# A change to a kernel

A Trainium2 kernel in raw Bass. Each change is traced through the code before it is run; then its result is given, and at the end why.

## The inputs

From the reference program:

~~~python
kernel_name = 'mk_recurrent_d1_jaxref_r4_1a1044'
_drawn_inputs = setup_inputs
def setup_inputs(seed: int=0):
    np.random.seed(seed)
    _w = jnp.asarray
    def _L0_attn_setup():
        import jax, jax.numpy as jnp
        import numpy as np
        BASE_THETA = 0.5
        K_DOP = 0.2
        K_NOR = 0.15
        K_SERO = 0.1
        DIM = 256
        key = jax.random.key(seed)
        ks = jax.random.split(key, 9)
        scale = 1.0 / np.sqrt(DIM)
        x = jax.random.normal(ks[0], (2, 512, DIM), dtype=jnp.float32)
        Wq = jax.random.normal(ks[1], (DIM, DIM), dtype=jnp.float32) * scale
        bq = jnp.zeros((DIM,), dtype=jnp.float32)
        Wk = jax.random.normal(ks[2], (DIM, DIM), dtype=jnp.float32) * scale
        bk = jnp.zeros((DIM,), dtype=jnp.float32)
        Wv = jax.random.normal(ks[3], (DIM, DIM), dtype=jnp.float32) * scale
        bv = jnp.zeros((DIM,), dtype=jnp.float32)
        Wo = jax.random.normal(ks[4], (DIM, DIM), dtype=jnp.float32) * scale
        bo = jnp.zeros((DIM,), dtype=jnp.float32)
        return {'x': x, 'Wq': Wq, 'bq': bq, 'Wk': Wk, 'bk': bk, 'Wv': Wv, 'bv': bv, 'Wo': Wo, 'bo': bo}
    _L0_attn_in = _L0_attn_setup()
    def _L0_ffn_setup():
        import jax, jax.numpy as jnp
        import numpy as np
        B, S, D, E, H = (4, 512, 256, 8, 1024)
        key = jax.random.key(seed)
        ks = jax.random.split(key, 7)
        scale_d = 1.0 / np.sqrt(D)
        scale_h = 1.0 / np.sqrt(H)
        return {'x': jax.random.normal(ks[0], (B, S, D), dtype=jnp.float32), 'Wr': jax.random.uniform(ks[1], (D, E), jnp.float32, -scale_d, scale_d), 'br': jnp.zeros((E,), jnp.float32), 'W1': jax.random.uniform(ks[2], (E, D, H), jnp.float32, -scale_d, scale_d), 'b1': jax.random.uniform(ks[3], (E, H), jnp.float32, -scale_d, scale_d), 'W2': jax.random.uniform(ks[4], (E, H, D), jnp.float32, -scale_h, scale_h), 'b2': jax.random.uniform(ks[5], (E, D), jnp.float32, -scale_h, scale_h)}
    _L0_ffn_in = _L0_ffn_setup()
    _d = {'L0_attn_x': _L0_attn_in['x'], 'L0_attn_Wq': _L0_attn_in['Wq'], 'L0_attn_bq': _L0_attn_in['bq'], 'L0_attn_Wk': _L0_attn_in['Wk'], 'L0_attn_bk': _L0_attn_in['bk'], 'L0_attn_Wv': _L0_attn_in['Wv'], 'L0_attn_bv': _L0_attn_in['bv'], 'L0_attn_Wo': _L0_attn_in['Wo'], 'L0_attn_bo': _L0_attn_in['bo'], 'L0_ffn_Wr': _L0_ffn_in['Wr'], 'L0_ffn_br': _L0_ffn_in['br'], 'L0_ffn_W1': _L0_ffn_in['W1'], 'L0_ffn_b1': _L0_ffn_in['b1'], 'L0_ffn_W2': _L0_ffn_in['W2'], 'L0_ffn_b2': _L0_ffn_in['b2']}
    _x0 = _d['L0_attn_x']
    _d['L0_attn_x'] = jax.random.normal(jax.random.fold_in(jax.random.key(seed), 1), (4, 1024, 256), dtype=_x0.dtype)
    del _x0
    return _d
def setup_inputs(seed=0):
    import zlib
    import numpy as np
    out = dict(_drawn_inputs(seed))
    spreads = {'L0_attn_bq': (0.0, 0.8),
     'L0_attn_bk': (0.0, 0.8),
     'L0_attn_bv': (0.0, 0.8),
     'L0_attn_bo': (0.0, 0.8),
     'L0_ffn_br': (0.0, 0.612)}
    factors = {'L0_attn_Wq': 4.104,
     'L0_attn_Wk': 3.927,
     'L0_attn_Wv': 3.808,
     'L0_attn_Wo': 3.193,
     'L0_ffn_Wr': 3.069,
     'L0_ffn_W1': 3.018,
     'L0_ffn_b1': 8.0,
     'L0_ffn_W2': 2.841,
     'L0_ffn_b2': 8.0}
    for name, (base, spread) in spreads.items():
        noise = np.random.default_rng([zlib.crc32(name.encode()), seed]).standard_normal(out[name].shape)
        drawn = base * np.exp(spread * noise) if base else spread * noise
        out[name] = jnp.asarray(drawn.astype(out[name].dtype))
    for name, factor in factors.items():
        out[name] = (out[name] * factor).astype(out[name].dtype)
    return out
~~~

## The kernel

This version passes the check below. Parts that the changes do not touch are left out, as marked.

~~~python
from contextlib import ExitStack
import concourse.bass as bass
from concourse import mybir
P = 128
F32 = mybir.dt.float32
F32R = mybir.dt.float32r
I32 = mybir.dt.int32
ALU = mybir.AluOpType
ACT = mybir.ActivationFunctionType
X = mybir.AxisListType.X
LN_EPS = 1e-5
BASE_THETA, K_SIGMOID, K_TANH, K_RELU = 0.5, 0.2, 0.15, 0.1
def block_attention_moe(nc, x, Wq, bq, Wk, bk, Wv, bv, Wo, bo, Wr, br, W1, b1, W2, b2, out):
# ... lines 14 to 37 left out
    with ExitStack() as ctx:
# ... lines 39 to 46 left out
        before = sb("before", [P, P])
# ... lines 48 to 76 left out
        passing_xT = sb("passing_xT", [P, DC, S])
# ... lines 78 to 438 left out
        def _(act):
# ... lines 440 to 451 left out
            def normalize(tiles):
                for i in tiles:
                    last = nc.scalar.activation(xn_all[:, i, :], xn_all[:, i, :], ACT.Identity,
                                                scale=rstd[:, i:i + 1], bias=shift[:, i:i + 1])
                last.then_inc(xn_act, 1)
            def keep_turned(i, q):
                act.wait_ge(turned, i * 4 + q + 1)
                if i == 1 and q == 0:
                    act.wait_ge(kept_out, 16)
                    act.wait_ge(logits_done, 2)
                kept = passing_xT if i < 2 else own_xT
                nc.scalar.activation(kept[:, q % 2, (q // 2) * HALF:(q // 2 + 1) * HALF], ps[:, TURN_BANKS[q], :],
                                     ACT.Copy).then_inc(turned_kept, 1)
            def high_u(b, q):
                act.wait_ge(u_done, b * 4 + q + 1)
                m, h, bank = u_job(b, q)
                nc.scalar.activation(u_hi[place_of_batch(b)][:, m, h * HALF:(h + 1) * HALF], ps[:, bank, :], ACT.Identity,
                                     bias=r_col[:, m:m + 1]).then_inc(u_high, 1)
            def high_v(b, q):
                act.wait_ge(v_done, b * 4 + q + 1)
                nc.scalar.activation(v_hi[place_of_batch(b)][:, 2 * q:2 * q + 2, 0:D], pair_of(ps[:, V_BANKS[b][q], :]), ACT.Copy
                                     ).then_inc(v_high, 1)
            def high_xT(b, chunks=range(DC)):
                if b > 1:
                    act.wait_ge(kept_in, 16 * (b - 1))
                else:
                    act.wait_ge(turned_kept, 12)
                if b == 1:
                    act.wait_ge(scores_done, TPB * 2)
                elif b == 3:
                    act.wait_ge(scores_done, 2 * TPB * 2)
                for k in chunks:
                    nc.scalar.activation(xnT_hi[place_of_batch(b)][:, k, :], own_xT[:, k, :], ACT.Copy
                                         ).then_inc(lnT_hi, 1)
            def high_w1(landed, par, raw, pieces):
                act.wait_ge(landed[0], landed[1] * 16)
                for cols in HIDDEN_HALVES[pieces]:
                    nc.scalar.activation(w1_hi[par][:, :, cols], raw[:, :, cols], ACT.Copy).then_inc(w1_high, 1)
            def high_w2(landed, par, raw, pieces):
                act.wait_ge(landed[0], landed[1] * 16)
                for piece in halves(raw)[pieces]:
                    nc.scalar.activation(w2_hi[par][:, piece, :], raw[:, piece, :], ACT.Copy).then_inc(w2_high, 1)
            both = slice(0, 2)
            def acts(n, h, beside=None):
                j = n % TPB
                bank, cols = ps[:, S_BANK + 2 * (j % 2) + h, :], slice(h * HALF, (h + 1) * HALF)
                act.wait_ge(scores_done, n * 2 + h + 1)
                nc.scalar.activation(theta[:, j % 2, cols], bank, ACT.Tanh, bias=c_half[:, n:n + 1], scale=0.5)
                nc.scalar.activation(tanh_s[:, cols], bank, ACT.Tanh, bias=c_all[:, n:n + 1]).then_inc(tanhs_done, 1)
                if beside:
                    beside()
                nc.scalar.activation(relu_s[:, cols], bank, ACT.Relu, bias=c_all[:, n:n + 1], scale=KR
                                     ).then_inc(acts_done, 1)
            def exps(n):
                j = n % TPB
                act.wait_ge(theta_done, n + 1)
                for h in range(2):
                    part = theta[:, j % 2, h * HALF:(h + 1) * HALF]
                    nc.scalar.activation(part, part, ACT.Exp, bias=neg_max[:, j % 2, 1:2], scale=-1.0,
                                         accum_out=exp_sums[:, h:h + 1] if n == NT - 1 else None).then_inc(exp_done, 1)
            def transposed_high_0(n):
                act.wait_ge(pT_done, n * 2 + 1)
                nc.scalar.activation(pT_hi[n % 2][:, 0:TPB // 2, :], blocks_of(pT_bank(n, 0)), ACT.Copy
                                     ).then_inc(pT_hi0, 1)
            def transposed_high(n):
                if n in ROUTING and n != NT - 2:
                    transposed_high_0(n)
                act.wait_ge(pT_done, n * 2 + 2)
                nc.scalar.activation(pT_hi[n % 2][:, TPB // 2:, :], blocks_of(pT_bank(n, 1)), ACT.Copy
                                     ).then_inc(pT_hi1, 1)
            def high_M(m):
                act.wait_ge(M_done, m + 1)
                nc.scalar.activation(M_hi[:, m, :], ps[:, M_BANK + m, 0:D], ACT.Copy).then_inc(M_high, 1)
            def high_xT_0(q):
                act.wait_ge(lnT_done, q + 1)
                nc.scalar.activation(xnT_hi[0][:, q % 2, (q // 2) * HALF:(q // 2 + 1) * HALF], ps[:, q, :],
                                     ACT.Copy).then_inc(lnT_hi, 1)
            square_root(0, slice(0, 4))
            act.wait_ge(scales_ready, 1)
            normalize(range(1))
# ... lines 532 to 539 stand in the diff
                high_xT_0(q)
            act.wait_ge(r_ready, 1)
            for q in range(2):
                high_u(0, q)
            nc.scalar.activation(bv_wide[:, :, :], bias_cols[:, BV:BV + DC].rearrange("p (c n) -> p c n", n=1
                                                                                      ).to_broadcast([P, DC, P]),
                                 ACT.Copy).then_inc(bv_ready, 1)
            act.wait_ge(woT_done, 1)
            nc.scalar.activation(woT[:, :, :], ps[:, 7, :].rearrange("p (c f) -> p c f", c=DC), ACT.Copy
                                 ).then_inc(woT_kept, 1)
            act.wait_ge(key_kept, 1)
            for g in range(4):
                nc.scalar.activation(spread_w[:, :, g * SPREAD:g * SPREAD + SM], small_w[:, :, 0:SM], ACT.Copy
                                     ).then_inc(spread_ready, 1)
            for q in range(2, 4):
                high_u(0, q)
            square_root(2, slice(3 * TPB, 4 * TPB))
            nc.scalar.activation(warm[:, 1:2], zeros[:, 0:1], ACT.Exp)
            act.wait_ge(c_ready, 1)
            acts(0, 0)
            act.wait_ge(G_done, 1)
            nc.scalar.activation(G_hi[:, :, :], pair_of(ps[:, 7, :]), ACT.Copy).then_inc(G_high, 1)
            acts(0, 1)
            for q in range(2):
                keep_turned(0, q)
            exps(0)
            for q in range(2, 4):
                keep_turned(0, q)
            for h in range(2):
                acts(1, h)
            nc.scalar.activation(warm[:, 2:3], zeros[:, 0:1], ACT.Sqrt)
            square_root(3, slice(TPB, 3 * TPB))
            transposed_high(0)
            nc.scalar.activation(warm[:, 3:4], zeros[:, 0:1], ACT.Exp)
            for q in range(2):
                high_v(0, q)
            exps(1)
            for q in range(2, 4):
                high_v(0, q)
            for n in range(1, TPB):
                if n + 1 < TPB:
                    for h in range(2):
                        if n < 3:
                            for q in KEPT_ORDER[h]:
                                keep_turned(n, q)
                        acts(n + 1, h)
                        if n + 2 == TPB and h == 0:
                            transposed_high(n)
                    if n == 1:
                        high_w1((w1_in[1], 1), 0, w1_raw_odd, both)
                    if n == 2:
                        high_w2((w2_in[1], 1), 0, w2_raw_odd, both)
                    if n + 2 < TPB:
                        transposed_high(n)
                    else:
                        high_xT(1)
                    exps(n + 1)
                else:
                    transposed_high(n)
            for q in range(4):
                high_u(1, q)
            for q in range(4):
                high_v(1, q)
            def row_high(u):
                act.wait_ge(rowT_done, u + 1)
                nc.scalar.activation(rowT_h[:, :, :], ps[:, ROW_BANK, :].rearrange("p (c n) -> p c n", c=DC),
                                     ACT.Copy).then_inc(rowT_hi, 1)
            def gelus(u, par):
                for j in range(4):
                    act.wait_ge(hid_done, u * 4 + j + 1)
                    act.wait_ge(hidT_ready, u * 4 + j + 1)
                    for c in range(2):
                        last = nc.scalar.activation(
                            hid[:, j % 2, c * UNIT:(c + 1) * UNIT], ps[:, HID_BANK + j, c * UNIT:(c + 1) * UNIT],
                            ACT.Gelu, bias=b1_now[:, par, 2 * j + c:2 * j + c + 1])
                    last.then_inc(gelu_done, 1)
                act.sem_inc(act_kept, 3)
            def gelus_half(u, par, beside=None):
                act.wait_ge(hid_done, u * 4 + 1)
                act.wait_ge(hidT_ready, u * 4 + 1)
                nc.scalar.activation(hid[:, 0, :], ps[:, HID_BANK, :], ACT.Copy).then_inc(act_kept, 1)
                if beside:
                    beside()
# ... lines 623 to 650 left out
            def units_of(e, u0, full, u1):
# ... lines 652 to 658 left out
                with act.Else():
                    gelus_half(u0, par, beside=lambda: high_w1(w1_landed, other, raw[0], slice(0, 1)))
# ... lines 661 to 721 left out
            with act.If(full_7 < last_u + 1):
                gelus_half(last_u, 1, beside=first_job)
# ... lines 724 to 729 left out
            for n in range(TPB + 1, NT):
                if n + 1 < NT:
                    acts(n + 1, 0)
                    acts(n + 1, 1, beside=(lambda: transposed_high_0(NT - 2)) if n == NT - 2 else None)
# ... lines 734 to 1143 left out
        def _(dve):
# ... lines 1145 to 1194 left out
            def thetas(n, halves=range(2), beside=None):
                j = n % TPB
                for h in halves:
# ... lines 1198 to 1201 left out
                    if beside and h:
                        beside()
# ... lines 1204 to 1221 left out
            def finish(n):
                dve.wait_ge(pv_done, n + 1)
                bank = o_bank(n)
                v.reciprocal(rden[:, n % 2:n % 2 + 1], bank[:, D:D + 1]).then_inc(rden_ready, 1)
                dve.wait_ge(rden_ready, n + 1)
                if n < TPB:
                    dve.wait_ge(kept_out, 16 * 2)
                    half = half_0[:, n, :]
                else:
                    if n >= TPB + 2:
                        dve.wait_ge(scaled, place[n - 2] + 1)
                    half = half_s[:, n % 2, :]
                v.scalar_tensor_tensor(half, bank[:, 0:D], rden[:, n % 2:n % 2 + 1], attn_const[:, :],
                                       ALU.mult, ALU.add).then_inc(half_s_ready, 1)
            def twos(at):
                v.memset(v_hi[at][:, :, D:D + 1].bitcast(F32), 2.0)
                v.memset(v_hi[at][:, :, D + 1:VW].bitcast(F32), 0.0)
                v.memset(v_lo[at][:, :, D:VW].bitcast(F32), 0.0)
            v.memset(ones[:, :], 1.0)
            twos(0)
            v.memset(onehot[:, :, 0:1].bitcast(F32), 0.0)
            v.memset(keep_scan[:, :, :], 1.0)
            v.memset(spread_w[:, :, :], 0.0)
            v.memset(R_parts[:, :, :].bitcast(F32), 0.0)
            step(v.memset(small_w[:, :, E + 1:PAD], 0.0))
            step(v.memset(keep_scan[:, :, 0:1], 0.0))
            def normalize(tiles):
                for i in tiles:
                    last = v.tensor_scalar(xn_all[:, i, :], xn_all[:, i, :], rstd[:, i:i + 1], shift[:, i:i + 1],
                                           ALU.mult, ALU.add)
                last.then_inc(xn_dve, 1)
            def low_M(m):
                dve.wait_ge(M_high, m + 1)
                v.tensor_tensor(M_lo[:, m, :], ps[:, M_BANK + m, 0:D], M_hi[:, m, :].bitcast(F32), ALU.subtract
                                ).then_inc(M_ready, 1)
            dve.wait_ge(x0_in[0], 16)
            step(row_statistics(range(4)))
            variances(0, 4)
            scales(0, 0, 4)
            dve.wait_ge(scales_ready, 1)
            normalize(range(1, 3))
            dve.wait_ge(biasT_done, 1)
            v.tensor_copy(bias_cols[:, :], ps[:, 6, BIAS_COL:BIAS_COL + 3 * DC]).then_inc(bias_kept, 1)
            dve.wait_ge(x0_in[1], 16)
            step(row_statistics(range(4, TPB)))
            variances(4, TPB)
            for m in range(DC):
                low_M(m)
            scales(1, 4, TPB)
            for q in range(2):
                low_xT_0(q)
            dve.wait_ge(r_done, 1)
            v.tensor_copy(r_col[:, :], padded(ps[:, 6, R_COL:R_COL + DC * PAD])[:, :, 0]).then_inc(r_ready, 1)
            dve.wait_ge(router_in, 16 * 2)
            dve.wait_ge(key_done, 1)
            v.tensor_copy(small_w[:, :, E], padded(ps[:, 7, KEY_COL:KEY_COL + DC * PAD])[:, :, 0]).then_inc(key_kept, 1)
            dve.wait_ge(key_kept, 1)
            spread = R_parts[:, :, :].rearrange("p c (g n) -> p c g n", n=SPREAD)
            table = small_w[:, :, 0:SM].rearrange("p c (a n) -> p c a n", a=1).to_broadcast([P, DC, 4, SM])
            step(v.tensor_copy(spread[:, :, :, 0:SM], table))
            v.tensor_tensor(spread[:, :, :, SM:2 * SM], table, spread[:, :, :, 0:SM].bitcast(F32),
                            ALU.subtract).then_inc(R_ready, 1)
            for q in range(2, 4):
                low_xT_0(q)
            for q in range(2):
                low_u(0, q)
            dve.wait_ge(pairs_in, 16 * 2)
            v.tensor_tensor_reduce(out=bq_all[:, :], in0=bq_all[:, :], in1=bk_all[:, :], scale=1.0, scalar=0.0,
                                   op0=ALU.mult, op1=ALU.add, accum_out=kappa[:, :])
            dve.wait_ge(x_in[3], 16)
            step(row_statistics(range(3 * TPB, 4 * TPB)))
            variances(3 * TPB, 4 * TPB)
            tiles = slice(0, TPB)
            dve.wait_ge(logits_done, 1)
            step(v.transpose(logits_t[:, :, :].rearrange("p i n -> p (i n)"), ps[:, 6, 0:TPB * 32]))
            step(v.tensor_scalar(c_all[:, tiles], logits_t[:, :, E], kappa[:, 0:1], None, ALU.add))
            step(v.tensor_tensor(c_all[:, tiles], logits_t[:, :, SM + E], c_all[:, tiles], ALU.add))
            v.tensor_scalar(c_half[:, tiles], c_all[:, tiles], 0.5, None, ALU.mult).then_inc(c_ready, 1)
            scales(2, 3 * TPB, 4 * TPB)
            for q in range(2, 4):
                low_u(0, q)
            over_rows = lambda n: br_all[:, :].rearrange("p (a e) -> p a e", a=1).to_broadcast([P, n, E])
            def take_logits(tiles, source):
                count = tiles.stop - tiles.start
                step(v.tensor_tensor(by_token(logits[:, :, tiles]), source[:, :, 0:E], over_rows(count), ALU.add))
            def assign(b):
                now, after = slice(b * TPB, (b + 1) * TPB), slice(b * TPB + 1, (b + 1) * TPB + 1)
                step(v.tensor_reduce(best[:, now], by_token(logits[:, :, now]), X, ALU.max))
                step(v.tensor_tensor(tagged[:, :, now], logits[:, :, now], over_experts(best[:, now], TPB), ALU.is_ge))
                step(v.scalar_tensor_tensor(tagged[:, :, now], tagged[:, :, now], float(-E), expert_key[:, :, now],
                                            ALU.mult, ALU.add))
                step(v.tensor_reduce(tag_all[:, now], by_token(tagged[:, :, now]), X, ALU.min))
                step(v.tensor_tensor(onehot[:, :, after], tagged[:, :, now], over_experts(tag_all[:, now], TPB),
                                     ALU.is_equal))
            def take_turned(i):
                b = TURNED[i]
                dve.wait_ge(logits_done, 2 + i)
                now = slice(b * TPB, (b + 1) * TPB)
                v.transpose(logits_t[:, :, :].rearrange("p i n -> p (i n)"), ps[:, 7, 0:TPB * 32]).then_inc(logits_taken, 1)
                dve.wait_ge(logits_taken, i + 1)
                score_offsets(now, logits_t[:, :, E])
                take_logits(now, logits_t)
            dve.wait_ge(x_in[2], 16)
            row_statistics(range(2 * TPB, 2 * TPB + 2))
            thetas(0, [0])
            row_statistics(range(2 * TPB + 2, 2 * TPB + 4))
            dve.wait_ge(G_high, 1)
            v.tensor_tensor(G_lo[:, :, :], pair_of(ps[:, 7, :]), G_hi[:, :, :].bitcast(F32), ALU.subtract
                            ).then_inc(G_ready, 1)
            take_logits(slice(0, TPB), logits_t)
            step(v.tensor_tensor(by_token(logits[:, :, 0:TPB]), by_token(logits[:, :, 0:TPB]),
                                 logits_t[:, :, SM:SM + E], ALU.add))
            dve.wait_ge(mixed, 2)
            thetas(0, [1])
            dve.wait_ge(const_done, 1)
            dve.wait_ge(bo_halved, 1)
            v.scalar_tensor_tensor(attn_const[:, :], ps[:, PT_BANK, 0:D], 0.5, bo_all[:, :], ALU.mult, ALU.add
                                   ).then_inc(const_kept, 1)
            row_statistics(range(2 * TPB + 4, 3 * TPB))
            dve.wait_ge(x_in[1], 16)
            step(row_statistics(range(TPB, 2 * TPB)))
            variances(TPB, 3 * TPB)
            thetas(1, [0])
            scales(3, TPB, 3 * TPB)
            dve.wait_ge(mixed, 5)
            thetas(1, [1])
            transposed_parts(0)
            for q in range(2):
                low_v(0, q)
            take_turned(0)
            for q in range(2, 4):
                low_v(0, q)
            dve.wait_ge(masks_ready, 3)
            assign(0)
            v.tensor_copy(ones_r[:, :], ones[:, :])
# ... lines 1357 to 1364 stand in the diff
            transposed_parts(2)
            finish(1)
            take_turned(2)
            assign(TURNED[2])
            v.tensor_tensor_scan(flat(running), flat(keep_scan), flat(onehot).bitcast(F32), 0.0, ALU.mult, ALU.add
                                 ).then_inc(onehot_ready, 1)
            thetas(4)
            transposed_parts(3)
            finish(2)
            dve.wait_ge(ranks_done, 1)
            counts = ps[:, 7, E * NT:E * NT + E]
            v.tensor_scalar(units_i[:, 2, :], counts, float(P - 1), None, ALU.add)
            step(v.tensor_scalar(units_i[:, 0, :], counts, float(UNIT - 1), None, ALU.add))
            v.tensor_scalar(units_i[:, 3, :], units_i[:, 2, :], 8, None, ALU.arith_shift_right)
            step(v.tensor_scalar(units_i[:, 1, :], units_i[:, 0, :], 8, None, ALU.arith_shift_right))
            step(v.tensor_scalar(units_f[:, 0, :], units_i[:, 1, :], 1.0, None, ALU.max))
            step(v.tensor_tensor_scan(units_f[:, 1, :], ones[:, 0:E], units_f[:, 0, :], 0.0, ALU.mult, ALU.add))
            v.memset(first_unit[:, 0:1], 0)
            v.tensor_copy(first_unit[:, 1:E + 1], units_f[:, 1, :])
            for i in range(2):
                v.tensor_scalar(last_unit[:, i:i + 1], units_f[:, 1, E - 1:E], -1.0 - i, None, ALU.add)
            step(v.tensor_tensor(units_f[:, 2, :], units_f[:, 1, :], units_f[:, 0, :], ALU.subtract))
            v.tensor_tensor(full_end[:, :], units_f[:, 2, :], units_i[:, 3, :], ALU.add)
            slots = logits
            step(v.scalar_tensor_tensor(slots[:, :, :], over_tiles(units_f[:, 2, :], NT), float(UNIT),
                                        ps[:, 7, 0:E * NT].rearrange("p (e i) -> p e i", e=E), ALU.mult, ALU.add))
            step(v.tensor_tensor(slots[:, :, :], slots[:, :, :], onehot[:, :, 1:].bitcast(F32), ALU.mult))
            step(v.tensor_reduce(slot_f[:, :], by_token(slots[:, :, :]), X, ALU.add))
            step(v.tensor_copy(slot_g[:, :], slot_f[:, :]))
            step(v.tensor_scalar(column_i[:, :], slot_g[:, :], 7, None, ALU.arith_shift_right))
            v.tensor_scalar(column[:, :], column_i[:, :], 1.0, None, ALU.mult).then_inc(slot_g_ready, 1)
            v.scalar_tensor_tensor(lane[:, :], column_i[:, :], float(-P), slot_g[:, :], ALU.mult, ALU.add
                                   ).then_inc(lanes_ready, 1)
            def lanes(pieces):
                for q in pieces:
                    some = slice(q * TPB, (q + 1) * TPB)
                    v.tensor_tensor(
                        at_lane[:, some, :],
                        lane[:, some].rearrange("p (i a) -> p i a", a=1).to_broadcast([P, TPB, P]),
                        lane_id[:, :].rearrange("p (a c) -> p a c", a=1).to_broadcast([P, TPB, P]), ALU.is_equal
                    ).then_inc(at_lane_ready, 1)
            thetas(5)
            transposed_parts(4)
            finish(3)
            thetas(6)
            transposed_parts(5)
            dve.wait_ge(masks_ready, 6)
            dve.wait_ge(turned, 3 * 4)
            dve.wait_ge(xn_out, 16 * B)
            dve.wait_ge(lanes_ready, 1)
            finish(4)
            lanes(range(0, 3))
            transposed_parts(6)
            thetas(7)
            finish(5)
            low_xT(1)
            lanes(range(3, 4))
            transposed_parts(7)
            finish(6)
            for q in range(4):
                low_u(1, q)
            dve.wait_ge(tokens_placed, 1)
            v.tensor_copy(b1_cols[:, :], ps[:, 7, B1_COL:B1_COL + E * HC])
            v.tensor_copy(sorted_token[:, :], ps[:, 7, 0:COLUMNS]).then_inc(tokens_ready, 1)
            finish(TPB - 1)
            for q in range(4):
                low_v(1, q)
            def row_low(u):
                dve.wait_ge(rowT_hi, u + 1)
                v.tensor_tensor(rowT_l[:, :, :], ps[:, ROW_BANK, :].rearrange("p (c n) -> p c n", c=DC),
                                rowT_h[:, :, :].bitcast(F32), ALU.subtract).then_inc(rowT_ready, 1)
            def hidden_parts(u):
                for j in range(4):
                    now = slice(2 * j, 2 * j + 2)
                    gelu = hid[:, j % 2, :].rearrange("p (c n) -> p c n", c=2)
                    dve.wait_ge(gelu_done, u * 4 + j + 1)
                    v.tensor_copy(hidT_h[:, now, :], gelu).then_inc(hidT_copied, 1)
                    dve.wait_ge(hidT_copied, u * 4 + j + 1)
                    v.tensor_tensor(hidT_l[:, now, :], gelu, hidT_h[:, now, :].bitcast(F32), ALU.subtract
                                    ).then_inc(hidT_ready, 1)
                dve.sem_inc(dve_kept, 2)
            def low_w1(e, other, i):
                raw, cols = [w1_raw_even, w1_raw_odd][other], HIDDEN_HALVES[i]
                dve.wait_ge(w1_high, e * 2 + i + 3)
                v.tensor_tensor(w1_lo[other][:, :, cols], raw[:, :, cols],
                                w1_hi[other][:, :, cols].bitcast(F32), ALU.subtract).then_inc(w1_split, 1)
# ... lines 1451 to 1458 stand in the diff
                    if c == 0:
                        dve.wait_ge(act_kept, u * 3 + 2)
                    else:
                        dve.wait_ge(gelu_done, u * 4 + 1)
                    v.tensor_copy(hidT_h[:, now, 0:P], first[:, now, :]).then_inc(hidT_copied, 1)
                    dve.wait_ge(hidT_copied, u * 4 + c + 1)
                    v.tensor_tensor(hidT_l[:, now, 0:P], first[:, now, :], hidT_h[:, now, 0:P].bitcast(F32), ALU.subtract
                                    ).then_inc(hidT_ready if c else dve_kept, 1)
                for s in range(1, 4):
                    now = slice(2 * s, 2 * s + 2)
                    gelu = half_gelus(s)
                    dve.wait_ge(gelu_done, u * 4 + s + 1)
                    if s == 1:
                        v.tensor_copy(hidT_h[:, now, 0:P], gelu).then_inc(hidT_copied, 1)
# ... lines 1473 to 1478 stand in the diff
                v.tensor_tensor(y_sb[:, :, :], pair_of(ps[:, Y_BANK, :]),
                                b2_all[par][:, :].rearrange("p (a d) -> p a d", a=1).to_broadcast([P, 2, D]), ALU.add
                                ).then_inc(y_biased, 1)
            def gate_product():
                v.scalar_tensor_tensor(g_sb[:, :, :], g_sb[:, :, :], 1.0, y_sb[:, :, :], ALU.add, ALU.mult
                                       ).then_inc(g_ready, 1)
            def gated(u):
                wait_apart(dve, y_tanh, u + 1)
                gate_product()
            def first_unit_of(u, full, e, par):
                other = 1 - par
                with dve.If(u < full):
                    hidden_parts(u)
                    row_low(u + 1)
                    low_w1(e, other, 0)
                with dve.Else():
                    parts_half(u, beside=lambda: low_w1(e, other, 0))
                    row_low(u + 1)
                low_w1(e, other, 1)
                low_w2(e, other, 0)
                following = limits_of(e + 1)
                dve.wait_ge(b2_in, e * 16 + 16)
                biased(u, par)
                return following
            def low_w2(e, other, i):
                raw = [w2_raw_even, w2_raw_odd][other]
                piece = halves(raw)[i]
                dve.wait_ge(w2_high, e * 2 + i + 3)
                v.tensor_tensor(w2_lo[other][:, piece, :], raw[:, piece, :],
                                w2_hi[other][:, piece, :].bitcast(F32), ALU.subtract).then_inc(w2_split, 1)
            def end_of(u1, e, par):
                low_w2(e, 1 - par, 1)
                gated(u1 - 1)
            def limits_of(e):
                return (dve.value_load(full_end[0:1, e:e + 1], min_val=0, max_val=MAX_UNITS),
                        dve.value_load(first_unit[0:1, e + 1:e + 2], min_val=1, max_val=MAX_UNITS))
            def other_units(u0, full, u1, e, par):
                with dve.If(u0 + 1 < u1):
                    with dve.If(u0 + 1 < full):
                        with dve.Fori(u0 + 1, full) as u:
                            gated(u - 1)
                            hidden_parts(u)
                            row_low(u + 1)
                            biased(u, par)
                    with dve.If(full < u1):
                        wait_apart(dve, y_tanh, full)
                        gate_product()
                        parts_half(full)
                        row_low(full + 1)
                        biased(full, par)
            row_low(0)
            u0, (full, u1) = 0, limits_of(0)
            for e in range(E - 1):
                if e == E - 2:
                    last_u = dve.value_load(last_unit[0:1, 0:1], min_val=E - 1, max_val=MAX_UNITS - 1)
                    before_last = dve.value_load(last_unit[0:1, 1:2], min_val=E - 2, max_val=MAX_UNITS - 2)
                following = first_unit_of(u0, full, e, e % 2)
                other_units(u0, full, u1, e, e % 2)
                end_of(u1, e, e % 2)
                u0, (full, u1) = u1, following
            u7, full_7 = u0, full
            dve.wait_ge(b2_in, 16 * E)
            with dve.If(u7 < last_u):
                hidden_parts(u7)
                row_low(u7 + 1)
                low_xT(2)
                biased(u7, 1)
                gated(u7)
            with dve.If(last_u < u7 + 1):
                low_xT(2)
            with dve.If(u7 + 1 < last_u):
                with dve.If(u7 + 2 < last_u):
                    with dve.Fori(u7 + 1, before_last) as u:
                        hidden_parts(u)
                        row_low(u + 1)
                        biased(u, 1)
                        gated(u)
                hidden_parts(before_last)
                row_low(last_u)
                thetas(TPB)
# ... lines 1559 to 1578 left out
            for n in range(TPB + 1, NT - 2):
# ... lines 1580 to 1582 left out
                finish(n - 1)
# ... lines 1584 to 1592 left out
            thetas(n, beside=lambda: transposed_parts(n - 1, [0]))
            transposed_parts(n - 1, [1])
            finish(n - 2)
            combined(n - 2)
            transposed_parts(n)
            finish(n - 1)
# ... lines 1599 to 1634 left out
~~~

## The check

Each version is built for the chip and then run in the instruction-level simulator with its race detector on. The run must end, and the outputs must be finite and agree with the reference within bounds. A version can fail by a data race, a semaphore race, a deadlock, NaN or inf, wrong values, a read of memory that it has not written, or a refusal by the build. The simulator fills memory that was never written with NaN and refuses most reads of bytes that still belong to an earlier tile.

## Change 1, to the kernel above

~~~diff
--- before.py
+++ after.py
@@ -532,8 +532,8 @@
             for m in range(DC):
                 high_M(m)
             high_xT_0(0)
+            high_xT_0(1)
             square_root(1, slice(4, TPB))
-            high_xT_0(1)
             act.wait_ge(scales_ready, 2)
             normalize(range(4, 6))
             for q in range(2, 4):
@@ -1357,8 +1357,8 @@
             v.tensor_copy(before_r[:, :], before[:, :])
             thetas(2)
             transposed_parts(1)
+            finish(0)
             take_turned(1)
-            finish(0)
             assign(TURNED[0])
             assign(TURNED[1])
             thetas(3)
@@ -1451,8 +1451,6 @@
             def parts_half(u, beside=None):
                 dve.wait_ge(hid_done, u * 4 + 2)
                 v.tensor_copy(hid[:, 1, :], ps[:, HID_BANK + 1, :]).then_inc(dve_kept, 1)
-                if beside:
-                    beside()
                 first = half_gelus(0)
                 for c in range(2):
                     now = slice(c, c + 1)
@@ -1473,6 +1471,8 @@
                         dve.wait_ge(hidT_copied, u * 4 + 3)
                     v.tensor_tensor(hidT_l[:, now, 0:P], gelu, hidT_h[:, now, 0:P].bitcast(F32), ALU.subtract
                                     ).then_inc(hidT_ready, 1)
+                    if s == 1 and beside:
+                        beside()
                 dve.sem_inc(hidT_copied, 1)
             def biased(u, par):
                 dve.wait_ge(y_done, u + 1)
~~~

### Trace

1. The diff, in order.
 - Hunk 1, ScalarE: `high_xT_0(1)` moves ahead of `square_root(1, slice(4, TPB))`. It touches PSUM bank 1, `xnT_hi[0]`, `lnT_done` and `lnT_hi`.
 - Hunk 2, VectorE: `finish(0)` moves ahead of `take_turned(1)`. It touches `o_bank(0)`, `rden`, `half_0[:, 0, :]`, `pv_done`, `kept_out`; `logits_done`, `logits_taken`, bank 7.
 - Hunk 3, VectorE: in `parts_half`, `beside()` moves from before `first = half_gelus(0)` to the end of trip s = 1. It touches `w1_high`, `w1_lo` and `w1_split`.

2. Hunk 1: can the wait be met? `high_xT_0(1)` waits `lnT_done` >= 2 and writes chunk 1, columns 0 to HALF. q = 0 writes chunk 0 of the same columns, so both need the same normalized tiles of the first half. Those come from `normalize(range(1))` here, `normalize(range(1, 3))` on VectorE, and one unprinted tile. The square root concerns tiles 4 to 7, which q = 2 and 3 use.

3. Does VectorE need `square_root(1)` first? It runs `low_M(m)` before `scales(1, 4, TPB)`, and `M_high` is raised before both moved calls. No printed dependency of the first-half transposes leads to the second-half root. `lnT_hi` still rises 1, 2, 3, 4 in q order. Hunk 1 only shifts time.

4. Hunk 3, counts for u = 0: `dve_kept` gets 1 from the copy to `hid[:, 1, :]` and 1 at c = 0, making 2, as in `hidden_parts`. `hidT_ready` gets 1 at c = 1 and 3 from s = 1..3, making 4. None of these moves.

5. Does the early wait on `w1_high` supply an order that c = 0 needs? c = 0 has `act_kept` >= u*3 + 2 and c = 1 has `gelu_done` >= u*4 + 1. The call `parts_half(full)` in `other_units` has no `beside`, so the body stands on its own waits there.

6. Can hunk 3 form a cycle? `low_w1(e, other, 0)` waits for `w1_high` e*2 + 3, which ScalarE raises in its `beside`. Trip s = 1 needs `gelu_done` u*4 + 2 for the current expert. The output `w1_lo[other]` belongs to the following expert, so a gelu of this unit has no data need for it. The order `low_w1` 0 then 1 and the `w1_split` order are kept. The hidden part of `gelus_half` could only matter through a wait on `w1_split`, and no printed line has one.

7. Hunk 2: can `kept_out` >= 32 arrive before `take_turned(1)`? `thetas(2)` precedes `finish(0)` and consumes `acts(2, 0)` and `acts(2, 1)`. On ScalarE all four `keep_turned(1, q)` are issued before `acts(2, 1)`. The second store then has its input, so this wait does not need `logits_taken` 2.

8. Why does `finish(0)` wait for `kept_out`? `keep_turned(1, 0)` waits for the same semaphore before overwriting `passing_xT`, together with `logits_done` 2, which protects TensorE's read of the first turned batch. `half_0` has TPB*D = 8*256 = 2048 columns, and `passing_xT` has DC*S = 2*1024 = 2048. A wait for both stores, only in the branch that takes `half_0`, points to the same bytes. The declaration of `half_0` is left out.

9. If they share bytes, who guards TensorE's read of turned batch 1? Its logits finish at `logits_done` 3. Formerly `take_turned(1)` waited `logits_done` >= 2 + 1 before `finish(0)` wrote. Now `finish(0)` holds only `pv_done` >= 1, `rden_ready` and `kept_out` >= 32. The store semaphore says nothing of TensorE's read of turned batch 1.

10. Does `pv_done` 1 imply `logits_done` 3? The Trainium skill's TensorE page states matmuls start and complete in program order, so it does only if the logits are issued before the product of tile 0. TensorE's block is left out. The printed VectorE order has `finish(1)` before `take_turned(2)`, which fits product first and logits second. Batch 2 goes to `own_xT`, where no guard is needed; batch 1 in `passing_xT` was the one pair in the opposite order. With a regular TensorE order, the write to `half_0[:, 0, :]` meets an unordered read of `passing_xT`.

11. Could hunk 2 deadlock instead? Only if the product of tile 0 stands behind work that needs `logits_taken` 2. `finish(1)` before `take_turned(2)` makes so late a product unlikely.

12. Hunks 1 and 3 appear harmless. Hunk 2 drops the only printed wait that puts the turned logits before the first write to `half_0`. The forecast is a data race on the bytes of `passing_xT`, subject to the unseen TensorE order.

Verdict before the run: it fails with a data race (chance of passing: 36 in 100).

### Result

The version read memory that it had not written, or went out of bounds.

~~~text
RuntimeError: Attempt to read data for sbuf tensor passing_xT (id: 47) accessed memory that's potentially conflicting with
  - half_0 (line 44, 
~~~

## Trying a fix

Steps 8 to 10 found this fault. The message, cut after "line 44,", names `passing_xT` (id 47) as read and `half_0` as the overlap. The repair must supply `logits_done` 3 before the write in `finish(0)`; placed after the reciprocal, it keeps hunk 2's order.

~~~diff
--- before.py
+++ after.py
@@ -1227,4 +1227,5 @@
                 if n < TPB:
                     dve.wait_ge(kept_out, 16 * 2)
+                    dve.wait_ge(logits_done, 3)
                     half = half_0[:, n, :]
                 else:
~~~

`logits_done` 3 puts TensorE's last logits read of `passing_xT` before any write to `half_0`. Before the change VectorE met this same wait ahead of `finish(0)`, so those logits need nothing from it. For later tiles the count is already reached. No space is added. The remaining risk is an unseen TensorE order in which the first product needs `logits_taken` 2, or a fault in hunk 3 hidden so far; both look unlikely. Chance of passing: 86 in 100.

The patched version passed the check.

The pass bears out that this wait is what was missing; it does not name the refused reader, and the patched version was not run on a chip. "TensorE's last logits read" rests on left-out lines. The forecast's risk that the first product needs `logits_taken` 2 was already excluded: in the failing run `half_0` was written before `take_turned(1)`. The patch cures the fault; for tiles 1 to 7 the wait is already met. Given up is the write of `finish(0)` ahead of those logits, while the reciprocal stays early. A wait just before `finish(0)` would also serve. Hunks 1 and 3 were not tested alone.

## Why change 1 failed

The rule comes from the check: while bytes belong to a tensor laid over another, most reads of them through the old one are refused. Before the change, the wait in `take_turned(1)` stood ahead of `finish(0)` on the same queue and kept its write to `half_0` behind the logits of turned batch 1. Hunk 2 put the write ahead of that wait, and a read of `passing_xT` came after it. That the reader is TensorE's logits is inferred, as its block is left out. A chip could be harmed (not run): the Trainium skill's architecture page calls unsynchronised access by two engines a real hazard, and attention values could replace operands of the router logits before they are read.

The trace in hindsight. The forecast named the wrong kind of failure in step 12, "The forecast is a data race on the bytes of `passing_xT`". Steps 8 to 10 had the right pair, the likely shared bytes and the lost `logits_done` 3.

What went unchecked was how the simulator meets such a pair. The accesses are to two tensors laid over the same bytes, and the check states that it "refuses most reads of bytes that still belong to an earlier tile"; here the later owner, `half_0`, held the bytes. Step 10 had already suggested that the product of tile 0 comes before the logits of i = 1, so the write could come before the read. In that order the check refuses the read, an outcome that step 12 did not name.

The run of the patched version showed no second fault.

To carry over. When a write to a tensor laid over another one moves ahead of a call on the same queue, list every reader of the old tensor and check that a wait still left before the write covers each, directly or through a chain of waits: here a store semaphore covered the DMAs but not the matmuls of turned batch 1. If the write can come first, the simulator may refuse the old tensor's read, as it did here.
